# A change to a kernel

A Trainium2 kernel in raw Bass. Each change is traced through the code before it is run; then its result is given, and at the end why.

## The inputs

From the reference program:

~~~python
kernel_name = 'mk_gnn_resnorm_d2_gnn_r32_2594b8'
~~~

The reference program's inputs, by name, type and shape:

~~~text
x: float32 [3125, 16]
src: int32 [103125]
dst: int32 [103125]
edge_attr_13: float32 [103125, 13]
L0_gnn_W1: float32 [16, 16]
L0_gnn_b1: float32 [16]
L0_gnn_W2: float32 [16, 16]
L0_gnn_b2: float32 [16]
L1_gnn_fnet_w1: float32 [13, 32]
L1_gnn_fnet_b1: float32 [32]
L1_gnn_fnet_w2: float32 [32, 256]
L1_gnn_fnet_b2: float32 [256]
L1_gnn_gru_w_ih: float32 [48, 16]
L1_gnn_gru_w_hh: float32 [48, 16]
L1_gnn_gru_b_ih: float32 [48]
L1_gnn_gru_b_hh: float32 [48]
~~~

## The kernel

This version passes the check below. Parts that the changes do not touch are left out, as marked.

~~~python
import concourse.bass as bass
from concourse import mybir
from contextlib import ExitStack
NODES, FEAT, EDGES, EDGE_FEAT, HIDDEN = 3125, 16, 103125, 13, 32
P = 125
NT = NODES // P
TILES = EDGES // P
CH = 11
CHUNKS = TILES // CH
POOL_T = 5
PE_T = CH - POOL_T
KEYS = 5
EC = PE_T * P
WIN = 8
SLOTS = CH * WIN
SPAN = 64
BLK = 456
BLOCKS = 7
ACCW = BLK * BLOCKS
BASE, TURN = 32, 64
GATES = 3 * FEAT
CW = CH * HIDDEN
XW = CH * WIN * FEAT
QUADS = 17
DEG, GCN1, GCN2, GRU1, GRU2 = range(5)
def gnn_kernel(nc, x_in, src_in, src_flat, keys_in, dst_in, first_in, edge_t, w1_in, b1_in, gw1_in, gb1_in, gw2_in, gb2_in,
               w2_in, b2_in, wih_t, whh_t, bih_in, bhh_in, ident_in, iota_in, slot_in, out):
    f32, i32, bf16, f16 = mybir.dt.float32, mybir.dt.int32, mybir.dt.bfloat16, mybir.dt.float16
    ALU, ACT, AX = mybir.AluOpType, mybir.ActivationFunctionType, mybir.AxisListType
    ds = bass.ds
    ctx = ExitStack()
    with ctx:
        def sb(name, shape, dt=f32):
            return ctx.enter_context(nc.sbuf_tensor(name, shape, dt))
        def sem(name):
            return ctx.enter_context(nc.semaphore(name))
        src_i = sb("src_i", [P, TILES], i32)
# ... lines 38 to 44 left out
        iota = sb("iota", [P, BLK])
# ... lines 46 to 56 left out
        gw_self = [sb(f"gw_self{k}", [TURN + FEAT, FEAT])[TURN:TURN + FEAT, :] for k in range(2)]
        bih = sb("bih", [P, GATES])
        bhh = sb("bhh", [P, GATES])
        keys = sb("keys", [P, KEYS])
        low_hot = sb("low_hot", [P, TILES, KEYS], bf16)
        idx = [sb(f"idx{s}", [P, POOL_T], i32) for s in range(4)]
        xsrc = [sb(f"xsrc{s}", [P, CH, FEAT]) for s in range(4)]
        key_row = [sb(f"key_row{s}", [P, EC], f16) for s in range(4)]
        key_hot = [sb(f"key_hot{s}", [P, KEYS * EC + 128 - P], bf16) for s in range(2)]
        window = [sb(f"window{s}", [P, SLOTS]) for s in range(2)]
        hidden_ring = [sb(f"hidden_ring{s}", [P, CW]) for s in range(2)]
        sums_sb = [sb(f"sums_sb{s}", [128, CW]) for s in range(2)]
        xsum_sb = [sb(f"xsum_sb{s}", [FEAT, SLOTS]) for s in range(2)]
        slots_sb = [sb(f"slots_sb{s}", [SLOTS, FEAT]) for s in range(2)]
        place = [sb(f"place{s}", [SLOTS, SPAN]) for s in range(2)]
        dst_i = hidden[:, 6 * TILES:7 * TILES].bitcast(i32)
        low_f, key_f, key_p = (hidden[:, k * TILES:(k + 1) * TILES] for k in (2, 3, 4))
# ... lines 74 to 85 left out
        x0 = sb("x0", [P, NT, FEAT])
        x1 = sb("x1", [P, NT, FEAT])
        table = sb("table", [P, NT, FEAT])
        parts = sb("parts", [P, 3, NT, FEAT], bf16)
        picked = sb("picked", [P, PE_T, KEYS, FEAT])
        y = sb("y", [P, NT, FEAT])
        z = sb("z", [P, NT, FEAT])
        dinv = sb("dinv", [P, NT, 1])
# ... lines 94 to 100 left out
        g_x = sb("g_x", [P, FEAT])
        g_hidden = hidden_ring[1][:, 0:HIDDEN]
        g_hidden_t = hidden_ring[0][0:HIDDEN, 0:P]
        g_prod = picked[:, :, :, :].rearrange("p j b f -> p (j b) f")[:, 0:FEAT, :]
        g_msg = sb("g_msg", [P, FEAT])
        bank = [ctx.enter_context(nc.psum_tensor(f"bank{i}", [128, 512], f32)) for i in range(8)]
        sum_bank, slot_bank, place_bank, mlp_bank = bank[0:2], bank[2:4], bank[4:6], bank[7]
        def pick_bank(ph, s):
            return bank[6] if ph == GCN1 else bank[6 + s]
        tables = [None] + [nc.dram_tensor(f"table_dram{k}", [NODES, FEAT], f32).ap() for k in range(1, 5)]
        keys_dram = nc.dram_tensor("keys_dram", [P, TILES], f16).ap()
        keys_flat = keys_dram.rearrange("(o p) t -> o (p t)", o=1)
# ... lines 113 to 122 left out
        idx_ready = sem("idx_ready")
        gather_turn = sem("gather_turn")
        load_turn = sem("load_turn")
        gathered = [None] + [[sem(f"gathered{k}_{s}") for s in range(4)] for k in range(1, 5)]
        keys_made = sem("keys_made")
        keys_stored = sem("keys_stored")
        key_row_in = [sem(f"key_row_in{s}") for s in range(4)]
        key_hot_ready = sem("key_hot_ready")
        parts_ready = sem("parts_ready")
        pick_done = sem("pick_done")
        picked_low = sem("picked_low")
        xsrc_ready = sem("xsrc_ready")
# ... lines 135 to 140 left out
        slots_copied = sem("slots_copied")
        placed = sem("placed")
        added = sem("added")
# ... lines 144 to 157 left out
        table_ready = sem("table_ready")
        table_stored = sem("table_stored")
# ... lines 160 to 172 left out
        N_CONSTS = 23
        SLOT_USES = [len(range(r, CHUNKS, 4)) for r in range(4)]
        ROOTS = (DEG, GCN2, GRU2)
        def steps(eng, step):
            for c in range(4):
                step(c, c % 2, c % 4, c // 4 + 1)
            with eng.Fori(0, QUADS) as i:
                for k in range(4, 8):
                    step(i * 4 + k, k % 2, k % 4, i + (k // 4 + 1))
            for c in (72, 73, 74):
                step(c, c % 2, c % 4, c // 4 + 1)
        def later(c, n):
            return not isinstance(c, int) or c >= n
        def within(c, ahead):
            return not isinstance(c, int) or c + ahead < CHUNKS
        def acc_view(t):
            return acc[:, 0:NODES].rearrange("f (p t) -> f t p", t=NT)[:, t, :]
        block = ctx.enter_context(nc.Block())
        @block.sync
        def _(sp):
# ... lines 193 to 209 left out
            for to, what in loads:
                sp.dma_start(to, what).then_inc(consts_in, 16)
            sp.wait_ge(keys_made, 1)
            sp.dma_start(keys_dram, key_f16).then_inc(keys_stored, 16)
            sp.wait_ge(keys_stored, 16)
            def load_keys(ph, c, r):
                if later(c, 4):
                    sp.wait_ge(key_hot_ready, c + ((ph - GCN1) * CHUNKS - 3))
                    sp.sem_inc(load_turn, 1)
                sp.dma_start(key_row[r][:, :], keys_flat[:, ds(c * (CH * P) + POOL_T * P, EC)].to_broadcast([P, EC])
                             ).then_inc(key_row_in[r], 16)
            def load_edges(c, s):
                if later(c, 2):
                    sp.wait_ge(mlp_done, c - 1)
                    sp.sem_inc(load_turn, 1)
                sp.dma_start(edges_sb[s][0:EDGE_FEAT, :], edge_t[:, ds(c * (CH * P), CH * P)]).then_inc(edges_in[s], 16)
            sp.wait_ge(flag_ready, 1)
            general = sp.value_load(flag_i[0:1, 0:1], min_val=0, max_val=1)
            for k in range(1, 5):
                sp.wait_ge(table_ready, k)
                sp.dma_start(tables[k].rearrange("(p t) f -> p t f", t=NT), table[:, :, :]).then_inc(table_stored, 16)
                def step(c, s, r, n):
                    if within(c, 2):
                        load_keys(k, c + 2, (r + 2) % 4)
                    if k == GCN1:
                        load_edges(c, s)
# ... lines 236 to 248 left out
        def _(pool):
            pool.wait_ge(flag_ready, 1)
            general = pool.value_load(flag_i[0:1, 0:1], min_val=0, max_val=1)
            for ph in range(GCN1, GRU2 + 1):
                pool.wait_ge(table_stored, 16 * ph)
                with pool.If(general < 1):
                    def gather(c, s, r, n):
                        pool.wait_ge(idx_ready, c + (1 + (ph - 1) * CHUNKS))
                        if later(c, 4):
                            pool.wait_ge(summed, c + (ph * CHUNKS - 3))
                        pool.sem_inc(gather_turn, 1)
                        for j in range(POOL_T):
                            pool.indirect_dma_start(
                                out=xsrc[r][:, j, :], out_offset=None, in_=tables[ph],
                                in_offset=bass.IndirectOffsetOnAxis(ap=idx[r][:, j:j + 1], axis=0)
                            ).then_inc(gathered[ph][r], 16)
                    steps(pool, gather)
                with pool.Else():
# ... lines 267 to 275 left out
        def _(act):
# ... lines 277 to 279 left out
            def relu_hidden(c, s, r, n):
                act.wait_ge(mlp_done, c + 1)
                nc.scalar.activation(hidden[:, ds(c * CW, CW)], mlp_bank[0:P, 0:CW], ACT.Relu).then_inc(hidden_ready, 1)
            def copy_hidden(ph, c, s):
                if later(c, 2):
                    act.wait_ge(summed, c + (ph * CHUNKS - 1))
                nc.scalar.activation(hidden_ring[s][:, :], hidden[:, ds(c * CW, CW)], ACT.Copy).then_inc(hidden_copied, 1)
            def copy_window(ph, c, s):
                if later(c, 2):
                    act.wait_ge(summed, c + (ph * CHUNKS - 1))
                nc.scalar.activation(window[s][:, :].rearrange("p (j n) -> p j n", n=WIN), onehot[:, ds(c * CH, CH), :], ACT.Copy
                                     ).then_inc(window_copied, 1)
            def copy_sums(ph, c, s):
                act.wait_ge(summed, c + (1 + ph * CHUNKS))
                if later(c, 2):
                    act.wait_ge(slotted, c + (ph * CHUNKS - 1))
                if ph >= GRU1:
                    nc.scalar.activation(sums_sb[s][:, :], sum_bank[s][:, 0:CW], ACT.Copy)
                nc.scalar.activation(xsum_sb[s][:, :], sum_bank[s][0:FEAT, CW:CW + SLOTS], ACT.Copy).then_inc(xsum_copied, 1)
            def copy_slots(ph, c, s):
                act.wait_ge(slotted, c + (1 + ph * CHUNKS))
                if later(c, 2):
                    act.wait_ge(placed, c + (ph * CHUNKS - 1))
                nc.scalar.activation(slots_sb[s][:, :], slot_bank[s][0:SLOTS, 0:FEAT], ACT.Copy).then_inc(slots_copied, 1)
            for ph in range(DEG, GRU2 + 1):
                if ph == GRU1:
                    act.wait_ge(hidden_ready, CHUNKS)
# ... lines 307 to 313 left out
                    def step(c, s, r, n):
                        if ph == GCN1:
                            relu_hidden(c, s, r, n)
                        if ph > DEG:
                            copy_window(ph, c, s)
                        if ph >= GRU1:
                            copy_hidden(ph, c, s)
                        copy_sums(ph, c, s)
                        if later(c, 1):
                            copy_slots(ph, c - 1, 1 - s)
# ... lines 324 to 342 left out
        def _(dve):
            chained = [0]
            def link(ins):
                chained[0] += 1
                ins.then_inc(v_step, 1)
                dve.wait_ge(v_step, chained[0])
            for free in (g_blocks, g_added, g_transposed, g_prod_ready):
                dve.sem_inc(free, 1)
            nc.vector.memset(ones[:, :], 1.0)
            nc.vector.memset(ones_half[:, :], 1.0)
            for s in range(2):
                nc.vector.memset(key_hot[s][:, KEYS * EC:], 0.0)
            link(nc.vector.memset(first_f[:, :], 1.0))
            dve.wait_ge(ints_in, 80)
            nc.vector.tensor_copy(first_f[0:CH, :], first_i[:, :])
            nc.vector.tensor_copy(dst_f[:, :], dst_i).then_inc(dst_ready, 1)
            dve.wait_ge(dst_ready, 1)
            dve.wait_ge(consts_in, 16 * (N_CONSTS + 1))
            for src, twice in ((low_f.bitcast(i32), key_f), (src_i[:, :], key_p)):
                link(nc.vector.tensor_copy(twice, src))
                link(nc.vector.tensor_scalar(twice, twice, -2.0, 1.0 / KEYS, ALU.add, ALU.mult))
                link(nc.vector.tensor_scalar(twice, twice, 12582912.0, None, ALU.add))
                link(nc.vector.tensor_scalar(twice, twice, -12582912.0, None, ALU.add))
            nc.vector.tensor_copy(key_f16, key_f).then_inc(keys_made, 1)
            link(nc.vector.tensor_copy(low_f, src_i[:, :]))
            link(nc.vector.scalar_tensor_tensor(low_f, key_p, -float(KEYS), low_f, ALU.mult, ALU.add))
            link(nc.vector.tensor_tensor(low_hot[:, :, :], low_f.rearrange("p (t o) -> p t o", o=1).to_broadcast([P, TILES, KEYS]),
                                         iota[:, 0:KEYS].rearrange("p (o w) -> p o w", o=1).to_broadcast([P, TILES, KEYS]),
                                         ALU.is_equal))
            dve.wait_ge(bases_ready, 1)
            half = 35 * CH
            rel = hidden[:, 0:TILES]
# ... lines 375 to 399 left out
            general = dve.value_load(flag_i[0:1, 0:1], min_val=0, max_val=1)
            def window_first(c):
                return dve.value_load(first_dst[0:1, ds(c * CH, 1)], min_val=0, max_val=NODES - 1)
            def add_placed(ph, c, s, first):
                dve.wait_ge(placed, c + (1 + ph * CHUNKS))
                if later(c, 1):
                    dve.wait_ge(added, c + ph * CHUNKS)
                nodes = acc[:, ds(first, SPAN)]
                nc.vector.tensor_tensor(nodes, nodes, place_bank[s][0:FEAT, 0:SPAN], ALU.add).then_inc(added, 1)
            def take_idx(ph, c, r, n):
                if later(c, 4):
                    dve.wait_ge(gathered[ph][r], (n - 1) * (16 * POOL_T))
                nc.vector.tensor_copy(idx[r][:, :], src_i[:, ds(c * CH, POOL_T)]).then_inc(idx_ready, 1)
            def make_key_hot(ph, c, s, r, n):
                dve.wait_ge(key_row_in[r], (n + (ph - GCN1) * SLOT_USES[r]) * 16)
                if later(c, 2):
                    dve.wait_ge(pick_done, c + ((ph - GCN1) * CHUNKS - 1))
                for a in range(KEYS):
                    last = nc.vector.tensor_scalar(key_hot[s][:, a * EC:(a + 1) * EC], key_row[r][:, :], keys[:, a:a + 1], None, ALU.is_equal)
                last.then_inc(key_hot_ready, 1)
            def pick_low(ph, c, s, r):
                dve.wait_ge(pick_done, c + (1 + (ph - GCN1) * CHUNKS))
                if later(c, 4):
                    dve.wait_ge(summed, c + (ph * CHUNKS - 3))
                if later(c, 1):
                    dve.wait_ge(xsrc_ready, c + (ph - GCN1) * CHUNKS)
                nc.vector.tensor_tensor(
                    picked[:, :, :, :].rearrange("p j b f -> p (j b) f"),
                    pick_bank(ph, s)[0:P, 0:PE_T * KEYS * FEAT].rearrange("p (m f) -> p m f", f=FEAT),
                    low_hot[:, ds(c * CH + POOL_T, PE_T), :].rearrange("p j (b o) -> p (j b) o", o=1)
                    .to_broadcast([P, PE_T * KEYS, FEAT]), ALU.mult).then_inc(picked_low, 1)
                dve.wait_ge(picked_low, c + (1 + (ph - GCN1) * CHUNKS))
                nc.vector.tensor_reduce(xsrc[r][:, POOL_T:CH, :], picked[:, :, :, :].rearrange("p j b f -> p j f b"),
                                        AX.X, ALU.add).then_inc(xsrc_ready, 1)
            def split_table():
                link(nc.vector.tensor_copy(parts[:, 0, :, :], table[:, :, :]))
                link(nc.vector.tensor_tensor(z[:, :, :], table[:, :, :], parts[:, 0, :, :], ALU.subtract))
                link(nc.vector.tensor_copy(parts[:, 1, :, :], z[:, :, :]))
                link(nc.vector.tensor_tensor(z[:, :, :], z[:, :, :], parts[:, 1, :, :], ALU.subtract))
                nc.vector.tensor_copy(parts[:, 2, :, :], z[:, :, :]).then_inc(parts_ready, 1)
            def make_place(ph, c, s):
                if later(c, 2):
                    dve.wait_ge(placed, c + (ph * CHUNKS - 1))
                nc.vector.tensor_scalar(place[s][:, :], iota[0:SLOTS, 0:SPAN], slot_node[:, ds(c, 1)], None,
                                        ALU.is_equal).then_inc(place_ready, 1)
            def widen(ph, c, s, r, n):
                dve.wait_ge(gathered[ph][r], n * (16 * POOL_T))
                if ph >= GRU1:
                    dve.wait_ge(xsrc_ready, c + (1 + (ph - GCN1) * CHUNKS))
                    if later(c, 2):
                        dve.wait_ge(summed, c + (ph * CHUNKS - 1))
                    nc.vector.tensor_tensor(
                        xwin[s].rearrange("p (j n i) -> p j n i", n=WIN, i=FEAT),
                        xsrc[r][:, :, :].rearrange("p j (o i) -> p j o i", o=1).to_broadcast([P, CH, WIN, FEAT]),
                        onehot[:, ds(c * CH, CH), :].rearrange("p j (n o) -> p j n o", o=1).to_broadcast([P, CH, WIN, FEAT]),
                        ALU.mult).then_inc(xwin_ready, 1)
            def normalise(to, turn):
                link(nc.vector.tensor_reduce(stat[:, :, :], y[:, :, :], AX.X, ALU.add))
                link(nc.vector.tensor_scalar(stat[:, :, :], stat[:, :, :], 1.0 / FEAT, None, ALU.mult))
                link(nc.vector.tensor_tensor(y[:, :, :], y[:, :, :], stat[:, :, :].to_broadcast([P, NT, FEAT]), ALU.subtract))
                link(nc.vector.tensor_tensor(z[:, :, :], y[:, :, :], y[:, :, :], ALU.mult))
                link(nc.vector.tensor_reduce(var[:, :, :], z[:, :, :], AX.X, ALU.add))
                nc.vector.tensor_scalar(var[:, :, :], var[:, :, :], 1.0 / FEAT, 1e-5, ALU.mult, ALU.add).then_inc(sqrt_in, 1)
                dve.wait_ge(sqrt_out, turn)
                link(nc.vector.reciprocal(var[:, :, :], var[:, :, :]))
                return nc.vector.tensor_tensor(to, y[:, :, :], var[:, :, :].to_broadcast([P, NT, FEAT]), ALU.mult)
            for ph in range(DEG, GRU2 + 1):
                link(nc.vector.memset(acc[:, :], 0.0))
                with dve.If(general < 1):
                    def step(c, s, r, n):
                        if ph > DEG and within(c, 2):
                            make_key_hot(ph, c + 2, s, (r + 2) % 4, n + (r + 2) // 4)
                        if later(c, 2):
                            first = window_first(c - 2)
                        if ph > DEG:
                            if within(c, 3):
                                take_idx(ph, c + 3, (r + 3) % 4, n + (r + 3) // 4)
                            widen(ph, c, s, r, n)
                        make_place(ph, c, s)
                        if later(c, 2):
                            add_placed(ph, c - 2, s, first)
                        if ph > DEG and within(c, 1):
                            pick_low(ph, c + 1, 1 - s, (r + 1) % 4)
                    if ph > DEG:
# ... lines 484 to 486 left out
                        make_key_hot(ph, 1, 1, 1, 1)
                        pick_low(ph, 0, 0, 0)
                    steps(dve, step)
                    for c in (73, 74):
                        add_placed(ph, c, c % 2, window_first(c))
                    dve.wait_ge(added, (ph + 1) * CHUNKS)
                with dve.Else():
                    if ph == GCN1:
                        dve.wait_ge(mlp_done, CHUNKS)
                    with dve.Fori(0, TILES) as t:
# ... lines 497 to 509 left out
                        if ph >= GRU1:
# ... lines 511 to 514 left out
                            dve.wait_ge(g_prod_ready, t + (2 + (ph - GRU1) * TILES))
                            nc.vector.tensor_reduce(g_msg[:, :], g_prod.rearrange("p i o -> p o i"), AX.X, ALU.add).then_inc(g_msg_ready, 1)
                        dve.wait_ge(g_blocks, t + (2 + ph * TILES))
                        dve.wait_ge(g_added, t + (1 + ph * TILES))
                        for b in range(BLOCKS):
                            part = acc[:, b * BLK:(b + 1) * BLK]
                            last = nc.vector.tensor_tensor(part, part, bank[b][0:FEAT, 0:BLK], ALU.add)
                        last.then_inc(g_added, 1)
                    dve.wait_ge(g_added, 1 + (ph + 1) * TILES)
                dve.nop().then_inc(node_free, 1)
                dve.wait_ge(node_sums, ph + 1)
                if ph == DEG:
                    count = bank[7][0:P, 0:NT * FEAT].rearrange("p (t f) -> p t f", f=FEAT)[:, :, 0:1]
                    nc.vector.tensor_scalar(stat[:, :, :], count, 1.0, None, ALU.max)
                    nc.vector.tensor_scalar(var[:, :, :], count, 1.0, None, ALU.add).then_inc(sqrt_in, 1)
                    dve.wait_ge(sqrt_out, 1)
                    link(nc.vector.reciprocal(dinv[:, :, :], var[:, :, :]))
                    link(nc.vector.reciprocal(inv_deg[:, :, :], stat[:, :, :]))
                    link(nc.vector.memset(scratch[0:EDGE_FEAT + 1, 0:2 * CH * P], 1.0))
                    nc.vector.tensor_tensor(table[:, :, :], x0[:, :, :], dinv[:, :, :].to_broadcast([P, NT, FEAT]),
                                            ALU.mult).then_inc(table_ready, 1)
                    dve.wait_ge(table_ready, 1)
                    split_table()
                elif ph <= GCN2:
                    edges_part, self_part = (bank[b][0:P, 0:NT * FEAT].rearrange("p (t f) -> p t f", f=FEAT) for b in (7, 6))
                    link(nc.vector.tensor_copy(y[:, :, :], edges_part))
                    link(nc.vector.tensor_tensor(y[:, :, :], y[:, :, :], self_part, ALU.add))
                    link(nc.vector.tensor_tensor(y[:, :, :], y[:, :, :], dinv[:, :, :].to_broadcast([P, NT, FEAT]), ALU.mult))
                    link(nc.vector.tensor_tensor(y[:, :, :], y[:, :, :], gb[ph - GCN1][:, :].rearrange("p (o f) -> p o f", o=1)
                                                 .to_broadcast([P, NT, FEAT]), ALU.add))
                    dve.wait_ge(table_stored, 16 * ph)
                    dve.wait_ge(table_turned, ph)
                    if ph == GCN1:
                        link(nc.vector.tensor_scalar(y[:, :, :], y[:, :, :], 0.0, None, ALU.max))
                        nc.vector.tensor_tensor(table[:, :, :], y[:, :, :], dinv[:, :, :].to_broadcast([P, NT, FEAT]),
                                                ALU.mult).then_inc(table_ready, 1)
                    else:
                        link(nc.vector.tensor_tensor(y[:, :, :], y[:, :, :], x0[:, :, :], ALU.add))
                        link(normalise(x1[:, :, :], 2))
                        nc.vector.tensor_copy(table[:, :, :], x1[:, :, :]).then_inc(table_ready, 1)
                    dve.wait_ge(table_ready, ph + 1)
                    split_table()
                else:
                    def wide3(ap, w):
                        return ap.to_broadcast([P, NT, w])
                    def bias(ap, w):
                        return ap.rearrange("p (o g) -> p o g", o=1).to_broadcast([P, NT, w])
# ... lines 562 to 578 left out
                    if ph == GRU1:
                        dve.wait_ge(table_stored, 16 * ph)
                        dve.wait_ge(table_turned, ph)
                        nc.vector.tensor_copy(table[:, :, :], y[:, :, :]).then_inc(table_ready, 1)
                        dve.wait_ge(table_ready, ph + 1)
                        split_table()
                    else:
                        link(nc.vector.tensor_tensor(y[:, :, :], y[:, :, :], x1[:, :, :], ALU.add))
                        link(normalise(z[:, :, :], 3))
                        nc.vector.tensor_copy(y[:, :, :], z[:, :, :]).then_inc(out_ready, 1)
        @block.tensor
        def _(pe):
# ... lines 591 to 602 left out
            def edge_mlp(c, s, r, n):
                pe.wait_ge(edges_in[s], (n * 2 - 1 + r // 2) * 16)
                if later(c, 1):
                    pe.wait_ge(hidden_ready, c)
                for j in range(CH):
                    last = mm(mlp_bank[0:P, j * HIDDEN:(j + 1) * HIDDEN], edges_sb[s][:, j * P:(j + 1) * P],
                              w1b1[:, :], start=True, stop=True)
                last.then_inc(mlp_done, 1)
            def pick(ph, c, s):
                pe.wait_ge(key_hot_ready, c + (1 + (ph - GCN1) * CHUNKS))
                behind = 1 if ph == GCN1 else 2
                if later(c, behind):
                    pe.wait_ge(picked_low, c + ((ph - GCN1) * CHUNKS + 1 - behind))
                for j in range(PE_T):
                    to = pick_bank(ph, s)[:, j * KEYS * FEAT:(j + 1) * KEYS * FEAT]
                    for a in range(KEYS):
                        for k in range(3):
                            last = mm(to, key_hot[s][:, a * EC + j * P:a * EC + j * P + 128], parts[:, k, a * KEYS:(a + 1) * KEYS, :],
                                      start=(a == 0 and k == 0), stop=(a == KEYS - 1 and k == 2))
                last.then_inc(pick_done, 1)
            def window_sums(ph, c, s, r, n):
                if later(c, 2):
                    pe.wait_ge(xsum_copied, c + (ph * CHUNKS - 1))
                if ph == DEG:
                    mm(sum_bank[s][0:FEAT, CW:CW + SLOTS], ones_half[:, :], onehot[:, ds(c * CH, CH), :],
                       start=True, stop=True).then_inc(summed, 1)
                    return
                pe.wait_ge(gathered[ph][r], n * (16 * POOL_T))
                pe.wait_ge(window_copied, c + (1 + (ph - GCN1) * CHUNKS))
                pe.wait_ge(xsrc_ready, c + (1 + (ph - GCN1) * CHUNKS))
                if ph >= GRU1:
                    pe.wait_ge(xwin_ready, c + (1 + (ph - GRU1) * CHUNKS))
                    pe.wait_ge(hidden_copied, c + (1 + (ph - GRU1) * CHUNKS))
                for j in range(CH):
                    if ph >= GRU1:
                        win = xwin[s][:, j * 128:(j + 1) * 128].rearrange("p (n i) -> p n i", i=FEAT)
                        for q in range(4):
                            mm(sum_bank[s][q * 32:(q + 1) * 32, j * 32:(j + 1) * 32],
                               hidden_ring[s][:, j * HIDDEN:(j + 1) * HIDDEN], win[:, :, q * 4:(q + 1) * 4],
                               start=True, stop=True, tile_position=(0, 32 * q))
                    last = mm(sum_bank[s][0:FEAT, CW + j * WIN:CW + (j + 1) * WIN], xsrc[r][:, j, :],
                              window[s][:, j * WIN:(j + 1) * WIN], start=True, stop=True)
                last.then_inc(summed, 1)
            def slot_sums(ph, c, s):
                pe.wait_ge(xsum_copied, c + (1 + ph * CHUNKS))
                if later(c, 2):
                    pe.wait_ge(slots_copied, c + (ph * CHUNKS - 1))
                to = slot_bank[s][0:SLOTS, 0:FEAT]
                if ph >= GRU1:
                    part = sums_sb[s][:, :].rearrange("p (m r) -> p r m", r=4)
                    for r in range(4):
                        mm(to, part[:, r, :], w2q[:, r, :], start=(r == 0), stop=False)
                    mm(to, xsum_sb[s][:, :], b2m[:, :], start=False, stop=True).then_inc(slotted, 1)
                else:
                    mm(to, xsum_sb[s][:, :], ident[0:FEAT, 0:FEAT], start=True, stop=True).then_inc(slotted, 1)
            def place_slots(ph, c, s):
                pe.wait_ge(slots_copied, c + (1 + ph * CHUNKS))
                pe.wait_ge(place_ready, c + (1 + ph * CHUNKS))
                if later(c, 2):
                    pe.wait_ge(added, c + (ph * CHUNKS - 1))
                mm(place_bank[s][0:FEAT, 0:SPAN], slots_sb[s][:, :], place[s][:, :], start=True, stop=True).then_inc(placed, 1)
            for ph in range(DEG, GRU2 + 1):
                if ph > DEG:
                    pe.wait_ge(table_ready, ph)
                    for t in range(NT):
                        last = mm(bank[t // 4][0:FEAT, (t % 4) * P:(t % 4 + 1) * P], table[:, t, :], ident[:, :],
                                  start=True, stop=True)
                    last.then_inc(table_turned, 1)
                    pe.wait_ge(table_t_ready, ph)
                with pe.If(general < 1):
                    def step(c, s, r, n):
                        if later(c, 2):
                            place_slots(ph, c - 2, s)
                        if later(c, 1):
                            slot_sums(ph, c - 1, 1 - s)
                        if ph > DEG and within(c, 1):
                            pick(ph, c + 1, 1 - s)
                        if ph == GCN1:
                            edge_mlp(c, s, r, n)
                        window_sums(ph, c, s, r, n)
                    if ph == GRU1:
                        pe.wait_ge(hidden_ready, CHUNKS)
                    if ph > DEG:
                        pe.wait_ge(parts_ready, ph)
                        pick(ph, 0, 0)
                    steps(pe, step)
# ... lines 689 to 732 left out
def kernel(**inputs):
# ... lines 734 to 736 left out
    def flat(name, shape):
        return np.ascontiguousarray(np.asarray(inputs[name]).reshape(shape))
    def turned(name, shape):
        return np.ascontiguousarray(np.asarray(inputs[name]).reshape(shape).T)
    slot_matrix = np.concatenate([np.kron(np.eye(CH), np.ones((1, WIN))), np.tile(np.arange(WIN), (1, CH))])
    slot_matrix[0] -= 1
    arrays = {
        "x": flat("x", (NODES, FEAT)),
        "src": turned("src", (TILES, P)), "src_flat": flat("src", (P, TILES)),
        "keys": np.arange(P * KEYS, dtype=np.float32).reshape(P, KEYS), "dst": turned("dst", (TILES, P)),
        "first": np.ascontiguousarray(np.asarray(inputs["dst"])[::P].reshape(CHUNKS, CH).T),
        "edge_t": turned("edge_attr_13", (EDGES, EDGE_FEAT)),
        "w1": flat("L1_gnn_fnet_w1", (EDGE_FEAT, HIDDEN)), "b1": flat("L1_gnn_fnet_b1", (1, HIDDEN)),
# ... lines 750 to 755 left out
        "iota": np.tile(np.arange(BLK, dtype=np.float32), (P, 1)),
# ... lines 757 to 759 left out
    args = [nc.dram_tensor(f"in_{n}", a.shape, mybir.dt.from_np(a.dtype), kind="ExternalInput").ap()
            for n, a in arrays.items()]
    out = nc.dram_tensor("out", (NODES, FEAT), mybir.dt.float32, kind="ExternalOutput").ap()
# ... lines 763 to 766 left out
~~~

## The check

Each version is built for the chip and then run in the instruction-level simulator with its race detector on. The run must end, and the outputs must be finite and agree with the reference within bounds. A version can fail by a data race, a semaphore race, a deadlock, NaN or inf, wrong values, a read of memory that it has not written, or a refusal by the build. The simulator fills memory that was never written with NaN and refuses most reads of bytes that still belong to an earlier tile. The race detector takes semaphore waits and drains, with what follows from them, as order. Queue order serves between TensorE's matmuls and transposes, except in the row-tile case below; on another engine it does not order a compute instruction's write after an earlier compute instruction's read, whatever the distance. It also counts as data races, when nothing orders them, two engines on one PSUM bank and 32-partition quadrant, reads included; two matmuls from different row tiles of one tiling mode into one bank and quadrant; and two Pool instructions in which different Q7 cores both read or both write the same 16 partitions, the cores being counted from each operand's start partition. A wait on an engine's compute instruction covers its earlier compute instructions. Most reads of SBUF or PSUM bytes last written under another tensor's name are refused, padding included.

## Change 1, to the kernel above

~~~diff
--- before.py
+++ after.py
@@ -7,10 +7,13 @@
 TILES = EDGES // P
 CH = 11
 CHUNKS = TILES // CH
-POOL_T = 5
-PE_T = CH - POOL_T
-KEYS = 5
-EC = PE_T * P
+POOL_T = (0, 6, 5, 6, 6)
+PE_MAX = CH - min(POOL_T[1:])
+POOL_MAX = max(POOL_T)
+KEYS, LOWS = 2, 13
+HELD = KEYS * LOWS
+ROWS = -(-NODES // HELD)
+EC = PE_MAX * P
 WIN = 8
 SLOTS = CH * WIN
 SPAN = 64
@@ -57,12 +60,12 @@
         gw_self = [sb(f"gw_self{k}", [TURN + FEAT, FEAT])[TURN:TURN + FEAT, :] for k in range(2)]
         bih = sb("bih", [P, GATES])
         bhh = sb("bhh", [P, GATES])
-        keys = sb("keys", [P, KEYS])
-        low_hot = sb("low_hot", [P, TILES, KEYS], bf16)
-        idx = [sb(f"idx{s}", [P, POOL_T], i32) for s in range(4)]
+        keys = sb("keys", [ROWS, KEYS])
+        low_hot = sb("low_hot", [P, CHUNKS * PE_MAX, LOWS], bf16)
+        idx = [sb(f"idx{s}", [P, POOL_MAX], i32) for s in range(4)]
         xsrc = [sb(f"xsrc{s}", [P, CH, FEAT]) for s in range(4)]
-        key_row = [sb(f"key_row{s}", [P, EC], f16) for s in range(4)]
-        key_hot = [sb(f"key_hot{s}", [P, KEYS * EC + 128 - P], bf16) for s in range(2)]
+        key_row = [sb(f"key_row{s}", [ROWS, EC], f16) for s in range(4)]
+        key_hot = [sb(f"key_hot{s}", [ROWS, KEYS * EC + 128 - P], bf16) for s in range(2)]
         window = [sb(f"window{s}", [P, SLOTS]) for s in range(2)]
         hidden_ring = [sb(f"hidden_ring{s}", [P, CW]) for s in range(2)]
         sums_sb = [sb(f"sums_sb{s}", [128, CW]) for s in range(2)]
@@ -86,8 +89,9 @@
         x0 = sb("x0", [P, NT, FEAT])
         x1 = sb("x1", [P, NT, FEAT])
         table = sb("table", [P, NT, FEAT])
-        parts = sb("parts", [P, 3, NT, FEAT], bf16)
-        picked = sb("picked", [P, PE_T, KEYS, FEAT])
+        parts = sb("parts", [ROWS, 3, HELD * FEAT], bf16)
+        picked = sb("picked", [P, PE_MAX * LOWS, FEAT])
+        held, left = (picked[0:ROWS, k * HELD:(k + 1) * HELD, :].rearrange("p t f -> p (t f)") for k in range(2))
         y = sb("y", [P, NT, FEAT])
         z = sb("z", [P, NT, FEAT])
         dinv = sb("dinv", [P, NT, 1])
@@ -101,12 +105,10 @@
         g_x = sb("g_x", [P, FEAT])
         g_hidden = hidden_ring[1][:, 0:HIDDEN]
         g_hidden_t = hidden_ring[0][0:HIDDEN, 0:P]
-        g_prod = picked[:, :, :, :].rearrange("p j b f -> p (j b) f")[:, 0:FEAT, :]
+        g_prod = picked[:, 0:FEAT, :]
         g_msg = sb("g_msg", [P, FEAT])
         bank = [ctx.enter_context(nc.psum_tensor(f"bank{i}", [128, 512], f32)) for i in range(8)]
-        sum_bank, slot_bank, place_bank, mlp_bank = bank[0:2], bank[2:4], bank[4:6], bank[7]
-        def pick_bank(ph, s):
-            return bank[6] if ph == GCN1 else bank[6 + s]
+        sum_bank, slot_bank, place_bank, pick_bank, mlp_bank = bank[0:2], bank[2], bank[3], bank[4:7], bank[7]
         tables = [None] + [nc.dram_tensor(f"table_dram{k}", [NODES, FEAT], f32).ap() for k in range(1, 5)]
         keys_dram = nc.dram_tensor("keys_dram", [P, TILES], f16).ap()
         keys_flat = keys_dram.rearrange("(o p) t -> o (p t)", o=1)
@@ -128,6 +130,7 @@
         keys_stored = sem("keys_stored")
         key_row_in = [sem(f"key_row_in{s}") for s in range(4)]
         key_hot_ready = sem("key_hot_ready")
+        held_in = sem("held_in")
         parts_ready = sem("parts_ready")
         pick_done = sem("pick_done")
         picked_low = sem("picked_low")
@@ -216,7 +219,8 @@
                 if later(c, 4):
                     sp.wait_ge(key_hot_ready, c + ((ph - GCN1) * CHUNKS - 3))
                     sp.sem_inc(load_turn, 1)
-                sp.dma_start(key_row[r][:, :], keys_flat[:, ds(c * (CH * P) + POOL_T * P, EC)].to_broadcast([P, EC])
+                w = (CH - POOL_T[ph]) * P
+                sp.dma_start(key_row[r][:, 0:w], keys_flat[:, ds(c * (CH * P) + POOL_T[ph] * P, w)].to_broadcast([ROWS, w])
                              ).then_inc(key_row_in[r], 16)
             def load_edges(c, s):
                 if later(c, 2):
@@ -228,6 +232,13 @@
             for k in range(1, 5):
                 sp.wait_ge(table_ready, k)
                 sp.dma_start(tables[k].rearrange("(p t) f -> p t f", t=NT), table[:, :, :]).then_inc(table_stored, 16)
+                sp.wait_ge(table_stored, 16 * k)
+                whole = ROWS - 1
+                sp.dma_start(held[0:whole, :], tables[k][0:whole * HELD, :].rearrange("(p t) f -> p (t f)", t=HELD)
+                             ).then_inc(held_in, 16)
+                rest = (NODES - whole * HELD) * FEAT
+                sp.dma_start(held[whole:ROWS, 0:rest], tables[k][whole * HELD:NODES, :].rearrange("(o t) f -> o (t f)", o=1)
+                             ).then_inc(held_in, 16)
                 def step(c, s, r, n):
                     if within(c, 2):
                         load_keys(k, c + 2, (r + 2) % 4)
@@ -257,7 +268,7 @@
                         if later(c, 4):
                             pool.wait_ge(summed, c + (ph * CHUNKS - 3))
                         pool.sem_inc(gather_turn, 1)
-                        for j in range(POOL_T):
+                        for j in range(POOL_T[ph]):
                             pool.indirect_dma_start(
                                 out=xsrc[r][:, j, :], out_offset=None, in_=tables[ph],
                                 in_offset=bass.IndirectOffsetOnAxis(ap=idx[r][:, j:j + 1], axis=0)
@@ -300,7 +311,7 @@
                 act.wait_ge(slotted, c + (1 + ph * CHUNKS))
                 if later(c, 2):
                     act.wait_ge(placed, c + (ph * CHUNKS - 1))
-                nc.scalar.activation(slots_sb[s][:, :], slot_bank[s][0:SLOTS, 0:FEAT], ACT.Copy).then_inc(slots_copied, 1)
+                nc.scalar.activation(slots_sb[s][:, :], slot_bank[0:SLOTS, 0:FEAT], ACT.Copy).then_inc(slots_copied, 1)
             for ph in range(DEG, GRU2 + 1):
                 if ph == GRU1:
                     act.wait_ge(hidden_ready, CHUNKS)
@@ -351,7 +362,7 @@
             nc.vector.memset(ones[:, :], 1.0)
             nc.vector.memset(ones_half[:, :], 1.0)
             for s in range(2):
-                nc.vector.memset(key_hot[s][:, KEYS * EC:], 0.0)
+                nc.vector.memset(key_hot[s][:, :], 0.0)
             link(nc.vector.memset(first_f[:, :], 1.0))
             dve.wait_ge(ints_in, 80)
             nc.vector.tensor_copy(first_f[0:CH, :], first_i[:, :])
@@ -360,15 +371,19 @@
             dve.wait_ge(consts_in, 16 * (N_CONSTS + 1))
             for src, twice in ((low_f.bitcast(i32), key_f), (src_i[:, :], key_p)):
                 link(nc.vector.tensor_copy(twice, src))
-                link(nc.vector.tensor_scalar(twice, twice, -2.0, 1.0 / KEYS, ALU.add, ALU.mult))
+                link(nc.vector.tensor_scalar(twice, twice, -float(LOWS // 2), 1.0 / LOWS, ALU.add, ALU.mult))
                 link(nc.vector.tensor_scalar(twice, twice, 12582912.0, None, ALU.add))
                 link(nc.vector.tensor_scalar(twice, twice, -12582912.0, None, ALU.add))
             nc.vector.tensor_copy(key_f16, key_f).then_inc(keys_made, 1)
             link(nc.vector.tensor_copy(low_f, src_i[:, :]))
-            link(nc.vector.scalar_tensor_tensor(low_f, key_p, -float(KEYS), low_f, ALU.mult, ALU.add))
-            link(nc.vector.tensor_tensor(low_hot[:, :, :], low_f.rearrange("p (t o) -> p t o", o=1).to_broadcast([P, TILES, KEYS]),
-                                         iota[:, 0:KEYS].rearrange("p (o w) -> p o w", o=1).to_broadcast([P, TILES, KEYS]),
-                                         ALU.is_equal))
+            link(nc.vector.scalar_tensor_tensor(low_f, key_p, -float(LOWS), low_f, ALU.mult, ALU.add))
+            lows = low_f.rearrange("p (c j) -> p c j", j=CH)
+            for j in range(PE_MAX):
+                at = low_hot[:, :, :].rearrange("p (c j) w -> p c j w", j=PE_MAX)[:, :, j, :]
+                of = lows[:, :, CH - PE_MAX + j:CH - PE_MAX + j + 1].to_broadcast([P, CHUNKS, LOWS])
+                last = nc.vector.tensor_tensor(at, of, iota[:, 0:LOWS].rearrange("p (o w) -> p o w", o=1)
+                                               .to_broadcast([P, CHUNKS, LOWS]), ALU.is_equal)
+            link(last)
             dve.wait_ge(bases_ready, 1)
             half = 35 * CH
             rel = hidden[:, 0:TILES]
@@ -405,17 +420,18 @@
                 if later(c, 1):
                     dve.wait_ge(added, c + ph * CHUNKS)
                 nodes = acc[:, ds(first, SPAN)]
-                nc.vector.tensor_tensor(nodes, nodes, place_bank[s][0:FEAT, 0:SPAN], ALU.add).then_inc(added, 1)
+                nc.vector.tensor_tensor(nodes, nodes, place_bank[0:FEAT, 0:SPAN], ALU.add).then_inc(added, 1)
             def take_idx(ph, c, r, n):
                 if later(c, 4):
-                    dve.wait_ge(gathered[ph][r], (n - 1) * (16 * POOL_T))
-                nc.vector.tensor_copy(idx[r][:, :], src_i[:, ds(c * CH, POOL_T)]).then_inc(idx_ready, 1)
+                    dve.wait_ge(gathered[ph][r], (n - 1) * (16 * POOL_T[ph]))
+                nc.vector.tensor_copy(idx[r][:, 0:POOL_T[ph]], src_i[:, ds(c * CH, POOL_T[ph])]).then_inc(idx_ready, 1)
             def make_key_hot(ph, c, s, r, n):
                 dve.wait_ge(key_row_in[r], (n + (ph - GCN1) * SLOT_USES[r]) * 16)
                 if later(c, 2):
                     dve.wait_ge(pick_done, c + ((ph - GCN1) * CHUNKS - 1))
+                w = (CH - POOL_T[ph]) * P
                 for a in range(KEYS):
-                    last = nc.vector.tensor_scalar(key_hot[s][:, a * EC:(a + 1) * EC], key_row[r][:, :], keys[:, a:a + 1], None, ALU.is_equal)
+                    last = nc.vector.tensor_scalar(key_hot[s][:, a * EC:a * EC + w], key_row[r][:, 0:w], keys[:, a:a + 1], None, ALU.is_equal)
                 last.then_inc(key_hot_ready, 1)
             def pick_low(ph, c, s, r):
                 dve.wait_ge(pick_done, c + (1 + (ph - GCN1) * CHUNKS))
@@ -423,27 +439,32 @@
                     dve.wait_ge(summed, c + (ph * CHUNKS - 3))
                 if later(c, 1):
                     dve.wait_ge(xsrc_ready, c + (ph - GCN1) * CHUNKS)
-                nc.vector.tensor_tensor(
-                    picked[:, :, :, :].rearrange("p j b f -> p (j b) f"),
-                    pick_bank(ph, s)[0:P, 0:PE_T * KEYS * FEAT].rearrange("p (m f) -> p m f", f=FEAT),
-                    low_hot[:, ds(c * CH + POOL_T, PE_T), :].rearrange("p j (b o) -> p (j b) o", o=1)
-                    .to_broadcast([P, PE_T * KEYS, FEAT]), ALU.mult).then_inc(picked_low, 1)
+                mine = CH - POOL_T[ph]
+                for j in range(0, mine, 2):
+                    m = min(2, mine - j) * LOWS
+                    low = low_hot[:, ds(c * PE_MAX + (PE_MAX - mine + j), m // LOWS), :]
+                    last = nc.vector.tensor_tensor(
+                        picked[:, j * LOWS:j * LOWS + m, :], pick_bank[j // 2][0:P, 0:m * FEAT].rearrange("p (m f) -> p m f", f=FEAT),
+                        low.rearrange("p j (b o) -> p (j b) o", o=1).to_broadcast([P, m, FEAT]), ALU.mult)
+                last.then_inc(picked_low, 1)
                 dve.wait_ge(picked_low, c + (1 + (ph - GCN1) * CHUNKS))
-                nc.vector.tensor_reduce(xsrc[r][:, POOL_T:CH, :], picked[:, :, :, :].rearrange("p j b f -> p j f b"),
+                nc.vector.tensor_reduce(xsrc[r][:, POOL_T[ph]:CH, :],
+                                        picked[:, 0:mine * LOWS, :].rearrange("p (j b) f -> p j f b", b=LOWS),
                                         AX.X, ALU.add).then_inc(xsrc_ready, 1)
-            def split_table():
-                link(nc.vector.tensor_copy(parts[:, 0, :, :], table[:, :, :]))
-                link(nc.vector.tensor_tensor(z[:, :, :], table[:, :, :], parts[:, 0, :, :], ALU.subtract))
-                link(nc.vector.tensor_copy(parts[:, 1, :, :], z[:, :, :]))
-                link(nc.vector.tensor_tensor(z[:, :, :], z[:, :, :], parts[:, 1, :, :], ALU.subtract))
-                nc.vector.tensor_copy(parts[:, 2, :, :], z[:, :, :]).then_inc(parts_ready, 1)
+            def split_table(ph):
+                dve.wait_ge(held_in, 32 * ph)
+                link(nc.vector.tensor_copy(parts[:, 0, :], held))
+                link(nc.vector.tensor_tensor(left, held, parts[:, 0, :], ALU.subtract))
+                link(nc.vector.tensor_copy(parts[:, 1, :], left))
+                link(nc.vector.tensor_tensor(left, left, parts[:, 1, :], ALU.subtract))
+                nc.vector.tensor_copy(parts[:, 2, :], left).then_inc(parts_ready, 1)
             def make_place(ph, c, s):
                 if later(c, 2):
                     dve.wait_ge(placed, c + (ph * CHUNKS - 1))
                 nc.vector.tensor_scalar(place[s][:, :], iota[0:SLOTS, 0:SPAN], slot_node[:, ds(c, 1)], None,
                                         ALU.is_equal).then_inc(place_ready, 1)
             def widen(ph, c, s, r, n):
-                dve.wait_ge(gathered[ph][r], n * (16 * POOL_T))
+                dve.wait_ge(gathered[ph][r], n * (16 * POOL_T[ph]))
                 if ph >= GRU1:
                     dve.wait_ge(xsrc_ready, c + (1 + (ph - GCN1) * CHUNKS))
                     if later(c, 2):
@@ -464,20 +485,21 @@
                 link(nc.vector.reciprocal(var[:, :, :], var[:, :, :]))
                 return nc.vector.tensor_tensor(to, y[:, :, :], var[:, :, :].to_broadcast([P, NT, FEAT]), ALU.mult)
             for ph in range(DEG, GRU2 + 1):
+                if ph > DEG:
+                    split_table(ph)
                 link(nc.vector.memset(acc[:, :], 0.0))
                 with dve.If(general < 1):
                     def step(c, s, r, n):
                         if ph > DEG and within(c, 2):
                             make_key_hot(ph, c + 2, s, (r + 2) % 4, n + (r + 2) // 4)
-                        if later(c, 2):
-                            first = window_first(c - 2)
+                        if later(c, 3):
+                            add_placed(ph, c - 3, 1 - s, window_first(c - 3))
                         if ph > DEG:
                             if within(c, 3):
                                 take_idx(ph, c + 3, (r + 3) % 4, n + (r + 3) // 4)
                             widen(ph, c, s, r, n)
-                        make_place(ph, c, s)
-                        if later(c, 2):
-                            add_placed(ph, c - 2, s, first)
+                        if later(c, 1):
+                            make_place(ph, c - 1, 1 - s)
                         if ph > DEG and within(c, 1):
                             pick_low(ph, c + 1, 1 - s, (r + 1) % 4)
                     if ph > DEG:
@@ -487,7 +509,8 @@
                         make_key_hot(ph, 1, 1, 1, 1)
                         pick_low(ph, 0, 0, 0)
                     steps(dve, step)
-                    for c in (73, 74):
+                    make_place(ph, 74, 0)
+                    for c in (72, 73, 74):
                         add_placed(ph, c, c % 2, window_first(c))
                     dve.wait_ge(added, (ph + 1) * CHUNKS)
                 with dve.Else():
@@ -521,6 +544,8 @@
                             last = nc.vector.tensor_tensor(part, part, bank[b][0:FEAT, 0:BLK], ALU.add)
                         last.then_inc(g_added, 1)
                     dve.wait_ge(g_added, 1 + (ph + 1) * TILES)
+                if ph < GRU2:
+                    link(nc.vector.memset(held, 0.0))
                 dve.nop().then_inc(node_free, 1)
                 dve.wait_ge(node_sums, ph + 1)
                 if ph == DEG:
@@ -533,8 +558,6 @@
                     link(nc.vector.memset(scratch[0:EDGE_FEAT + 1, 0:2 * CH * P], 1.0))
                     nc.vector.tensor_tensor(table[:, :, :], x0[:, :, :], dinv[:, :, :].to_broadcast([P, NT, FEAT]),
                                             ALU.mult).then_inc(table_ready, 1)
-                    dve.wait_ge(table_ready, 1)
-                    split_table()
                 elif ph <= GCN2:
                     edges_part, self_part = (bank[b][0:P, 0:NT * FEAT].rearrange("p (t f) -> p t f", f=FEAT) for b in (7, 6))
                     link(nc.vector.tensor_copy(y[:, :, :], edges_part))
@@ -552,8 +575,6 @@
                         link(nc.vector.tensor_tensor(y[:, :, :], y[:, :, :], x0[:, :, :], ALU.add))
                         link(normalise(x1[:, :, :], 2))
                         nc.vector.tensor_copy(table[:, :, :], x1[:, :, :]).then_inc(table_ready, 1)
-                    dve.wait_ge(table_ready, ph + 1)
-                    split_table()
                 else:
                     def wide3(ap, w):
                         return ap.to_broadcast([P, NT, w])
@@ -580,8 +601,6 @@
                         dve.wait_ge(table_stored, 16 * ph)
                         dve.wait_ge(table_turned, ph)
                         nc.vector.tensor_copy(table[:, :, :], y[:, :, :]).then_inc(table_ready, 1)
-                        dve.wait_ge(table_ready, ph + 1)
-                        split_table()
                     else:
                         link(nc.vector.tensor_tensor(y[:, :, :], y[:, :, :], x1[:, :, :], ALU.add))
                         link(normalise(z[:, :, :], 3))
@@ -610,14 +629,13 @@
                 last.then_inc(mlp_done, 1)
             def pick(ph, c, s):
                 pe.wait_ge(key_hot_ready, c + (1 + (ph - GCN1) * CHUNKS))
-                behind = 1 if ph == GCN1 else 2
-                if later(c, behind):
-                    pe.wait_ge(picked_low, c + ((ph - GCN1) * CHUNKS + 1 - behind))
-                for j in range(PE_T):
-                    to = pick_bank(ph, s)[:, j * KEYS * FEAT:(j + 1) * KEYS * FEAT]
+                if later(c, 1):
+                    pe.wait_ge(picked_low, c + (ph - GCN1) * CHUNKS)
+                for j in range(CH - POOL_T[ph]):
+                    to = pick_bank[j // 2][:, (j % 2) * LOWS * FEAT:(j % 2 + 1) * LOWS * FEAT]
                     for a in range(KEYS):
                         for k in range(3):
-                            last = mm(to, key_hot[s][:, a * EC + j * P:a * EC + j * P + 128], parts[:, k, a * KEYS:(a + 1) * KEYS, :],
+                            last = mm(to, key_hot[s][:, a * EC + j * P:a * EC + j * P + 128], parts[:, k, a * LOWS * FEAT:(a + 1) * LOWS * FEAT],
                                       start=(a == 0 and k == 0), stop=(a == KEYS - 1 and k == 2))
                 last.then_inc(pick_done, 1)
             def window_sums(ph, c, s, r, n):
@@ -627,7 +645,7 @@
                     mm(sum_bank[s][0:FEAT, CW:CW + SLOTS], ones_half[:, :], onehot[:, ds(c * CH, CH), :],
                        start=True, stop=True).then_inc(summed, 1)
                     return
-                pe.wait_ge(gathered[ph][r], n * (16 * POOL_T))
+                pe.wait_ge(gathered[ph][r], n * (16 * POOL_T[ph]))
                 pe.wait_ge(window_copied, c + (1 + (ph - GCN1) * CHUNKS))
                 pe.wait_ge(xsrc_ready, c + (1 + (ph - GCN1) * CHUNKS))
                 if ph >= GRU1:
@@ -645,9 +663,9 @@
                 last.then_inc(summed, 1)
             def slot_sums(ph, c, s):
                 pe.wait_ge(xsum_copied, c + (1 + ph * CHUNKS))
-                if later(c, 2):
-                    pe.wait_ge(slots_copied, c + (ph * CHUNKS - 1))
-                to = slot_bank[s][0:SLOTS, 0:FEAT]
+                if later(c, 1):
+                    pe.wait_ge(slots_copied, c + ph * CHUNKS)
+                to = slot_bank[0:SLOTS, 0:FEAT]
                 if ph >= GRU1:
                     part = sums_sb[s][:, :].rearrange("p (m r) -> p r m", r=4)
                     for r in range(4):
@@ -658,9 +676,9 @@
             def place_slots(ph, c, s):
                 pe.wait_ge(slots_copied, c + (1 + ph * CHUNKS))
                 pe.wait_ge(place_ready, c + (1 + ph * CHUNKS))
-                if later(c, 2):
-                    pe.wait_ge(added, c + (ph * CHUNKS - 1))
-                mm(place_bank[s][0:FEAT, 0:SPAN], slots_sb[s][:, :], place[s][:, :], start=True, stop=True).then_inc(placed, 1)
+                if later(c, 1):
+                    pe.wait_ge(added, c + ph * CHUNKS)
+                mm(place_bank[0:FEAT, 0:SPAN], slots_sb[s][:, :], place[s][:, :], start=True, stop=True).then_inc(placed, 1)
             for ph in range(DEG, GRU2 + 1):
                 if ph > DEG:
                     pe.wait_ge(table_ready, ph)
@@ -671,15 +689,15 @@
                     pe.wait_ge(table_t_ready, ph)
                 with pe.If(general < 1):
                     def step(c, s, r, n):
-                        if later(c, 2):
-                            place_slots(ph, c - 2, s)
-                        if later(c, 1):
-                            slot_sums(ph, c - 1, 1 - s)
                         if ph > DEG and within(c, 1):
                             pick(ph, c + 1, 1 - s)
                         if ph == GCN1:
                             edge_mlp(c, s, r, n)
                         window_sums(ph, c, s, r, n)
+                        if later(c, 1):
+                            slot_sums(ph, c - 1, 1 - s)
+                        if later(c, 2):
+                            place_slots(ph, c - 2, s)
                     if ph == GRU1:
                         pe.wait_ge(hidden_ready, CHUNKS)
                     if ph > DEG:
@@ -743,7 +761,7 @@
     arrays = {
         "x": flat("x", (NODES, FEAT)),
         "src": turned("src", (TILES, P)), "src_flat": flat("src", (P, TILES)),
-        "keys": np.arange(P * KEYS, dtype=np.float32).reshape(P, KEYS), "dst": turned("dst", (TILES, P)),
+        "keys": np.arange(ROWS * KEYS, dtype=np.float32).reshape(ROWS, KEYS), "dst": turned("dst", (TILES, P)),
         "first": np.ascontiguousarray(np.asarray(inputs["dst"])[::P].reshape(CHUNKS, CH).T),
         "edge_t": turned("edge_attr_13", (EDGES, EDGE_FEAT)),
         "w1": flat("L1_gnn_fnet_w1", (EDGE_FEAT, HIDDEN)), "b1": flat("L1_gnn_fnet_b1", (1, HIDDEN)),
~~~

### Trace

1. Hunks in order.
- Constants: `POOL_T` per phase, `PE_MAX` = 6, `POOL_MAX` = 6, `KEYS, LOWS` = 2, 13, `HELD` = 26, `ROWS` = 121, `EC` = 750.
- Buffers: `keys`, `low_hot`, `idx`, `key_row`, `key_hot`, `parts`, `picked` reshaped; `held`, `left` are views of `picked`; `g_prod` re-expressed.
- Banks: slot 2, place 3, pick 4 to 6, mlp 7. New semaphore `held_in`.
- SP: key row width `w`; waits `table_stored`, then loads `held` in two DMAs.
- Pool: gather count. ACT: single slot bank.
- DVE: whole `key_hot` memset, key and low arithmetic, `low_hot` loop, `add_placed`, `take_idx`, `make_key_hot`, `pick_low`, `split_table`, `widen`; step order; `make_place` one chunk late, `add_placed` three late; `held` memset; old split calls and waits removed.
- PE: pick into three banks, slot and place waits, step order. Host `keys` shape.

2. Key arithmetic. For src = 13k + l, (src - 6)/13 = k + (l - 6)/13, at most 6/13 from k, so rounding gives k and low = l in 0..12. Largest src 3124 = 13*240 + 4. `keys` row p holds 2p, 2p+1, so node = 26p + 13a + l, which matches `held` row p and `parts[:, k, a*208:(a+1)*208]`. Key 240 is row 120, a = 0. f16 holds 240 exactly.

3. Space per partition: `low_hot` 8250 to 11700 bytes, `picked` 1920 to 4992, `parts` 2400 to 2496, two `key_hot` 15012 to 6012, `idx` +16. The net falls. One pick bank holds 2*208 = 416 fp32 of 512, and six tiles take three banks.

4. Is all of `held` written before `split_table`? 26*120 = 3120, so `rest` = 5*16 = 80 elements on partition 120; columns 80..415 come from `link(nc.vector.memset(held, 0.0))`, run in phases DEG to GRU1. That memset completes before `table_ready` is incremented, and SP waits for `table_ready`, then for `table_stored` 16*k, before both loads. DVE waits `held_in` 32*ph, the full sum of both loads, and phase ph+1's loads cannot start until DVE has passed that wait. No partial count can satisfy it.

5. Does the memset of `held` race the last `tensor_reduce` of `picked`? DVE passes `added` (ph+1)*75; that follows placed, slots_copied, slotted, xsum_copied and `summed` for chunk 74, and PE's sum waited for `xsrc_ready` of chunk 74. Ordered. After the split, `pick_low` overwrites `left`, still read by the last unlinked copy. `link(nc.vector.memset(acc[:, :], 0.0))` stands between, and its wait covers the earlier copy.

6. Rewriting `parts` against PE reads of the previous phase: `pick_low` for chunk 74 waited `pick_done`. PE waits `parts_ready` ph before `pick(ph, 0, 0)`. The removed `table_ready` waits guarded DVE reading `table`; that read is gone, and `held_in` follows `table_ready` anyway. The next `table` write waits `table_stored` and `table_turned`.

7. Key rows. GCN1: w = 625, offset c*1375 + 750; chunk 74 ends at 103125, the end. GCN2: w = 750, offset 625, same end. `make_key_hot` reads the same w. Pick with a=0, j=4 in GCN1 reads columns 500..627, and 625..627 were never compared: the whole-buffer memset supplies zeros. After GCN2 they hold old 0/1 values, affecting only output partitions 125..127, which `[0:P]` never reads. a=1, j=5 ends at 1503, the width. Overwrites wait `pick_done` for c-2.

8. `low_hot` index c*6 + j stands for tile 5 + j. `pick_low` with mine = 5 starts at c*6 + 1, tile 6; with mine = 6 at tile 5. For mine = 5, j = 4: m = 13, bank 6 columns 0..207, `picked` 52..64. The reduce covers 65 groups, output 5 tiles. Operands start on partition 0, and one input only is PSUM. The strided `at` writes are disjoint and `link(last)` covers them.

9. Pick banks are now single. `pick` of chunk c waits `picked_low` c + (ph-1)*75, all readers of chunk c-1 (increment on the last read, earlier ones covered). At c = 0 the banks were read as transposes, closed by `table_t_ready`. A second group in a bank starts after the first has finished, so clearing bits loses nothing. K = 121 spans the array as before. Bank 7 belongs to the MLP alone.

10. Slot bank 2: `slot_sums` c waits `slots_copied` c + ph*75, copies through c-1. Place bank 3: waits `added` through c-1. Both readers are finished before the write. `slots_sb[s]` and `place[s]` keep their two-chunk waits on `placed`.

11. Does the new order cycle? Take c = 10. PE: pick 11 needs key_hot 11 and picked_low 10, both DVE step 9. Window 10 needs ACT's window 10 (summed 8), and in GRU DVE's widen 10. DVE before that: key_hot 12 needs pick 10 (PE step 9); add 7 needs placed 7 (PE step 9); take_idx 13 needs gathers of 9. Slot 9 needs xsum 9 and slots_copied 8, ACT step 9. Place 8 needs place_ready 8 (DVE step 9), added 7 (DVE step 10, before any need of PE step 10). ACT copy_slots 9 needs slot 9 and placed 7. DVE's make_place 9 needs placed 7; pick_low 11 needs pick 11, PE's first work of the step. Acyclic.

12. Edges. c = 0: no make_place, no add. c = 3: add 0, with no `added` wait, after the linked acc memset. c = 74: DVE adds 71, places 73; afterwards `make_place(ph, 74, 0)` waits placed 0..72, given by PE step 74, then adds 72, 73, 74. place_ready totals 75, added totals 75. PE's own closing calls are in omitted lines; its steps still end with slot 73 and place 72, as the old order did, so the remaining work is unchanged. DEG: the same counts without picks.

13. `xsrc[r][:, 5, :]` changes writer between GCN1 and GCN2. Old uses all ended before `added` reached the phase total. Gathers wait `summed` inside the phase; counts of 96 or 80 per chunk match DVE and PE on per-phase semaphores. `take_idx` writes exactly the columns gathered.

14. The general branch is partly omitted; `g_prod` remains `[P, 16, 16]` in `picked`, and nothing printed there conflicts.

15. The riskiest access is `held` sharing bytes with `picked`; it is closed by `sp.wait_ge(table_ready, k)` after the linked memset and by `dve.wait_ge(held_in, 32 * ph)`. The next riskiest are the single slot and place banks, closed by the one-chunk waits. No fault follows from the printed lines; the forecast is a pass, with residual doubt on unseen lines.

Verdict before the run: it passes the check (chance of passing: 85 in 100).

### Result

The version passed the check.

## Why change 1 passed

A near version read memory that it had not written, or went out of bounds:

~~~text
RuntimeError: Attempt to read data for sbuf tensor key_hot0 (id: 46) accessed memory that's partially uninitialized
~~~

From that version to this one:

~~~diff
--- before.py
+++ after.py
@@ -363,5 +363,5 @@
             nc.vector.memset(ones_half[:, :], 1.0)
             for s in range(2):
-                nc.vector.memset(key_hot[s][:, KEYS * EC:], 0.0)
+                nc.vector.memset(key_hot[s][:, :], 0.0)
             link(nc.vector.memset(first_f[:, :], 1.0))
             dve.wait_ge(ints_in, 80)
~~~

The easiest place to break was the padded read of `key_hot`. `pick` takes 128 columns per tile from `a * EC + j * P`, but a tile has only 125. Phase GCN1 now has `POOL_T` 6, so `w` is 5 * 125 = 625 while `EC` stays 750. `make_key_hot` therefore fills columns 0..624 and 750..1374. With j = 4 the matmul reads 500..627 for a = 0 and 1250..1377 for a = 1, so 625..627 and 1375..1377 are unwritten by any compare.

The near version cleared only `key_hot[s][:, KEYS * EC:]`, columns 1500..1502. Its message names `key_hot0` as "partially uninitialized"; the first pick of GCN1, on slot 0, is the likely reader. `nc.vector.memset(key_hot[s][:, :], 0.0)` writes every column first. In the old kernel `EC` equalled the compared width, so the tail memset was enough.

The rule, from the check and the message, is that every byte an operand of such a matmul reads must have been written, padding included. These columns feed only output partitions 125..127, and `pick_bank[j // 2][0:P, ...]` does not read those, so wrong values there would not reach the output (chip behaviour not run).

The other risks close as well: `held_in` at 32 * ph guards `held`, and the `slots_copied`, `added` and `picked_low` waits guard the single banks.

The trace in hindsight. The forecast was right. Step 7 decided it: it found columns 625..627 uncompared in GCN1 and named the whole-buffer memset that fills them, which is the line the near version lacks. It gave only the a = 0 range; 1375..1377 for a = 1 is the same case and has the same cure. The words of step 9 that bank 7 belongs to the MLP alone hold only for the chunk loop: after the loop DVE reads node sums from bank 7 (`count`, `edges_part`). Steps 12 and 14 left PE's closing calls and much of the general branch to omitted lines, and step 9 relied on `table_t_ready`, whose increment is not printed. The pass settles these for the paths the check runs; whether the general branch was run is not shown.

To carry over. When a buffer's row stride is fixed at the largest phase's width but a phase fills less, compare each padded read (here 128 columns per 125-column tile) with the columns that the narrowest, earliest phase has written, for every row block and not only at the buffer's end.
